# A change to a kernel

A Trainium2 kernel in raw Bass for eight cores. Each change is traced through the code before it is run; then its result is given, and at the end why.

## The inputs

The reference program's inputs, by name, type and shape, before any split over the cores:

~~~text
L0_attn_x: float32 [4, 1024, 256]
L0_attn_Wq: float32 [256, 256]
L0_attn_bq: float32 [256]
L0_attn_Wk: float32 [256, 256]
L0_attn_bk: float32 [256]
L0_attn_Wv: float32 [256, 256]
L0_attn_bv: float32 [256]
L0_attn_W1: float32 [256, 256]
L0_attn_b1: float32 [256]
L0_attn_W2: float32 [1024, 256]
L0_attn_b2: float32 [1024]
L0_attn_W3: float32 [256, 1024]
L0_attn_b3: float32 [256]
L0_ffn_Wq: float32 [256, 256]
L0_ffn_Wk: float32 [256, 256]
L0_ffn_Wv: float32 [256, 256]
L0_ffn_Wo: float32 [256, 256]
L0_ffn_g1: float32 [256]
L0_ffn_b1: float32 [256]
L0_ffn_g2: float32 [256]
L0_ffn_b2: float32 [256]
L0_ffn_Wg: float32 [256, 8]
L0_ffn_W1: float32 [8, 256, 128]
L0_ffn_W2: float32 [8, 128, 256]
~~~

## The kernel

This version passes the check below. Parts that the changes do not touch are left out, as marked.

~~~python
import math
from contextlib import ExitStack
import concourse.bass as bass
from concourse import mybir
ACT = mybir.ActivationFunctionType
ALU = mybir.AluOpType
AX = mybir.AxisListType
F32 = mybir.dt.float32
F32R = mybir.dt.float32r
BF16 = mybir.dt.bfloat16
U32 = mybir.dt.uint32
CORES = 8
P = 128
NB, S, D = 4, 1024, 256
HID = 1024
NH, DK = 16, 16
NE, EH = 8, 128
T = S // P
K = D // P
HALF = 512
C = S // HALF
TH = T // C
M2 = HID // P
LN_EPS = 1e-5
NORM_FLOOR = 1e-24
PARTS = 2
NPOS = 3
STACK = NPOS * DK
SHIFT_ROWS = 2
ROWS = 64
RING = 10
SLOTS = 4
VW = 32
QUARTER = HALF // 4
class LayerNorm:
    def __init__(self, sb, nc, name, mhalf, groups, once=None, twice=0):
        tiles, self.groups, self.mhalf = groups[-1].stop, groups, mhalf
        self.columns = [[0] * (g < (len(groups) if once is None else once)) + [1] * (g < twice)
                        for g in range(len(groups))]
        self.stats = sb(f"{name}_stats", [P, tiles, 6])
        self.mean_var = sb(f"{name}_mean_var", [P, tiles, 2])
        self.spread = sb(f"{name}_spread", [P, tiles, 2 if twice else 1])
        self.rstd = sb(f"{name}_rstd", [P, tiles, 2 if twice else 1])
        self.stats_done = nc.alloc_semaphore(f"{name}_stats_done")
        self.moments_done = nc.alloc_semaphore(f"{name}_moments_done")
        self.spread_done = nc.alloc_semaphore(f"{name}_spread_done")
        self.rstd_ready = nc.alloc_semaphore(f"{name}_rstd_ready")
    def tile_stats(self, dve, t, src):
        dve.bn_stats(self.stats[:, t, :], src).then_inc(self.stats_done, 1)
    def moments(self, dve, g):
        some = self.groups[g]
        dve.wait_ge(self.stats_done, some.stop)
        for t in some:
            dve.bn_aggr(self.mean_var[:, t, :], self.stats[:, t, :]).then_inc(self.moments_done, 1)
        dve.wait_ge(self.moments_done, some.stop)
        tiles = slice(some.start, some.stop)
        for u in self.columns[g]:
            scale, add = ((1.0, LN_EPS), (1.0 + LN_EPS, LN_EPS * LN_EPS))[u]
            dve.tensor_scalar(self.spread[:, tiles, u], self.mean_var[:, tiles, 1], scale, add, ALU.mult, ALU.add)\
                .then_inc(self.spread_done, 1)
    def roots(self, pool, g):
        some, columns = self.groups[g], self.columns[g]
        tiles, factors = slice(some.start, some.stop), slice(columns[0], columns[-1] + 1)
        pool.wait_ge(self.spread_done, sum(len(c) for c in self.columns[:g + 1]))
        pool.tensor_tensor(self.rstd[:, tiles, factors], self.spread[:, tiles, factors],
                           self.mhalf[:, 0:len(some) * len(columns)].rearrange("p (t u) -> p t u", u=len(columns)),
                           ALU.pow).then_inc(self.rstd_ready, 1)
    def wait_roots(self, eng, g):
        eng.wait_ge(self.rstd_ready, g + 1)
    def normalise(self, dve, t, dst, src, factor=0):
        return dve.tensor_scalar(dst, src, self.mean_var[:, t, 0:1], self.rstd[:, t, factor:factor + 1],
                                 ALU.subtract, ALU.mult)
def three_products(pe, out, w, m, first, last):
    pe.matmul(out, w[0], m[0], start=first, stop=False)
    pe.matmul(out, w[0], m[1], start=False, stop=False)
    return pe.matmul(out, w[1], m[0], start=False, stop=last)
def build(nc, a, out):
    with ExitStack() as ctx:
        def sb(name, shape, dt=F32):
            return ctx.enter_context(nc.sbuf_tensor(name, shape, dt))
        size = {F32: 4, F32R: 4, BF16: 2}
        def region(*layers):
            held, buffers = [], []
            for layer in layers:
                held.append(sum(math.prod(shape[1:]) * size[dt] for _, shape, dt in layer))
            for layer in layers[:-1]:
                with ExitStack() as layer_ctx:
                    buffers += [layer_ctx.enter_context(nc.sbuf_tensor(*buffer)) for buffer in layer]
            buffers += [sb(*buffer) for buffer in layers[-1]]
            if held[-1] < max(held):
                sb(f"{layers[-1][0][0]}_room", [P, (max(held) - held[-1]) // 4])
            return buffers
        def weight_pair(name, shape):
            hi = sb(f"{name}_hi", shape, F32R)
            lo, raw = region([(f"{name}_lo", shape, F32R)], [(f"{name}_raw", shape, F32)])
            return (hi, lo), raw
        def flat(buffer):
            return buffer[:, :, :].rearrange("p a b -> p (a b)")
        def semaphore(name):
            return nc.alloc_semaphore(name)
# ... lines 101 to 158 left out
        banks = ctx.enter_context(nc.psum_tensor("banks", [P, 8, HALF], F32))
        X, Y = 0, 4
# ... lines 161 to 177 left out
        loaded = {n: semaphore(f"{n}_loaded") for n in weights if n != "WqkT"}
        wqk_loaded = [semaphore(f"wqk_loaded{k}") for k in range(K)]
        turn = {n: i for i, n in enumerate(loaded)}
        first_hi_cut, first_cut = semaphore("wqk_hi_cut"), semaphore("wqk_cut")
        hi_cut, later_cut = (semaphore(f"weights_{n}") for n in ("hi_cut", "later_cut"))
        def load_weights(eng, n):
            eng.dma_start(weights[n][2][:, :, :], a[n].rearrange("(k p) n -> p k n", p=P))\
                .then_inc(loaded[n], 16)
        def cut_weights_hi(act, n):
            hi, lo, raw = weights[n]
            act.wait_ge(loaded[n], 16)
            act.activation(hi[:, :, :], raw[:, :, :], ACT.Copy).then_inc(hi_cut, 1)
        def cut_weights_lo(eng, n):
            hi, lo, raw = weights[n]
            eng.wait_ge(hi_cut, turn[n] + 1)
            eng.tensor_tensor(lo[:, :, :], raw[:, :, :], hi[:, :, :].bitcast(F32), ALU.subtract)\
                .then_inc(later_cut, 1)
        def wait_weights(pe, n):
            pe.wait_ge(later_cut, turn[n] + 1)
        ident_zeroed, ident_ready = semaphore("ident_zeroed"), semaphore("ident_ready")
        consts, ones_set = semaphore("consts_loaded"), semaphore("v_ones_set")
        rows_loaded, rows_spread, rows_copied = (semaphore(f"bias_rows_{n}") for n in ("loaded", "spread", "copied"))
# ... lines 200 to 207 left out
        x_loaded = [semaphore(f"x_loaded{g}") for g in range(PAIRS)]
        x_normed = semaphore("x_normed")
        xT_ready, xT_hi, xT_lo = (semaphore(f"xT_{n}") for n in ("ready", "hi", "lo"))
        qk_ready, qk_biased = semaphore("qk_ready"), semaphore("qk_biased")
        squared, floored, rnorm_ready = semaphore("squared"), semaphore("floored"), semaphore("rnorm_ready")
        q_scaled = semaphore("q_scaled")
        v_ready, v_hi, v_lo = semaphore("v_ready"), semaphore("v_hi"), semaphore("v_lo")
        fold_ready, fold_hi, fold_lo = semaphore("fold_ready"), semaphore("fold_hi"), semaphore("fold_lo")
        w1_rows_loaded, moved = semaphore("w1_rows_loaded"), semaphore("b1_moved_steps")
        qkT_ready, qkT_hi, qkT_lo = (semaphore(f"qkT_{n}") for n in ("ready", "hi", "lo"))
        tile_ready, f32_done = semaphore("tile_ready"), semaphore("f32_done")
        hi_done, lo_done = semaphore("hi_done"), semaphore("lo_done")
        o_ready, den_inverted, o_done = semaphore("o_ready"), semaphore("den_inverted"), semaphore("o_done")
        h3_ready, h3_biased, h3_normed = semaphore("h3_ready"), semaphore("h3_biased"), semaphore("h3_normed")
        x1_done = semaphore("x1_done")
        prepared, rows_zeroed = semaphore("buffers_prepared"), semaphore("last_rows_zeroed")
        wo_last_loaded, last_ready = semaphore("wo_last_loaded"), semaphore("last_heads_ready")
        wo_added, last_added = semaphore("wo_added"), semaphore("last_heads_added")
        last_scaled, last_part_added = semaphore("last_head_scaled"), semaphore("last_head_part_added")
        a_normed, z_done = semaphore("a_normed"), semaphore("z_done")
        unit_hi, rest_done, again_done = semaphore("unit_hi"), semaphore("rest_done"), semaphore("unit_again")
        unit_ready = semaphore("unit_ready")
        av_ready, av_copied, vh_ready = semaphore("av_ready"), semaphore("av_copied"), semaphore("vh_ready")
        q_loaded = [semaphore(f"q_loaded{n}") for n in range(SLOTS)]
        k_loaded = [semaphore(f"k_loaded{n}") for n in range(SLOTS)]
        shift_loaded = [semaphore(f"shift_loaded{n}") for n in range(SLOTS)]
        max_ready, max_read = semaphore("max_ready"), semaphore("max_read")
        shift_hi_done, shift_cut = semaphore("shift_hi_done"), semaphore("shift_cut")
        negated_done = semaphore("negated_done")
        st_ready, exp_done, pv_done = semaphore("st_ready"), semaphore("exp_done"), semaphore("pv_done")
        o_copied = semaphore("o_copied")
        inv_done = semaphore("inv_done")
        aoT_ready = semaphore("aoT_ready")
        aoT_hi, aoT_lo = semaphore("aoT_hi"), semaphore("aoT_lo")
        wo_ready, m_normed = semaphore("wo_ready"), semaphore("m_normed")
        xfT_ready, xf_done, xf_hi, xf_lo = (semaphore(f"xf_{n}") for n in ("ready", "done", "hi", "lo"))
        gate_ready, choose, gap_exp_done = semaphore("gate_ready"), semaphore("choose"), semaphore("gap_exp_done")
        up_ready, up_hi, up_lo = semaphore("up_ready"), semaphore("up_hi"), semaphore("up_lo")
        down_ready, y_summed, y_normed = semaphore("down_ready"), semaphore("y_summed"), semaphore("y_normed")
        part_scaled, part_added = semaphore("part_scaled"), semaphore("part_added")
        out_done, out_stored = semaphore("out_done"), semaphore("out_stored")
        CUT_P = [0, T]
        CUT_H1 = [2 * T, 2 * T + K + M2]
        CUT_H2 = [2 * T + K, 2 * T + 2 * K + M2]
        CUT_A = 2 * (T + K + M2)
        def bank_of(n):
            if n < 2 * T:
                return X + n % 4
            for c in range(C):
                if CUT_H1[c] <= n < CUT_H1[c] + K:
                    return Y + n - CUT_H1[c]
            return Y + (n - CUT_H2[0]) % 4 if n < CUT_H1[1] else X + (n - CUT_H2[1]) % 4
        AX_BANK = (X, Y + 2)
        UNITS = ((1, 0, 0, 2), (1, 1, 0, 3), (0, 0, 0, 0), (0, 1, 0, 1), (1, 0, 1, 2), (1, 1, 1, 3))
        EARLY_UNITS = 4
        AV_BANK = (4, 5, 0, 1)
        AGAIN_AT = (1, 2)
        def unit_block(n, at):
            which, m, c, _ = UNITS[n]
            return key_blocks[c][:, NPOS * m + at, :] if which else query_blocks[m][:, at, :]
        ST, ST_BANKS, PV = 4, 3, 7
        DIRECT = 2
        WO_BANK, LAST_BANK = 2, ((1, 6, 2, 0), (5, 3, 1, 6))
        GATE_BANK, UP_BANK, DOWN_BANK, FINAL_BANK = 6, (7, 0, 1), (2, 4), (7, 0, 1, 4)
        def last_out(n, t):
            return banks[:, LAST_BANK[n][t], 0:D]
# ... lines 274 to 286 left out
        TURNS = list(max_bank_turns())
        STEP = {turn: n + 1 for n, turn in enumerate(TURNS)}
        READ = {turn: n + 1 for n, turn in enumerate(t for t in TURNS if t[0] != "maxima")}
        LATE_BANK = {STEP["head", NH - 3]: 3, STEP["head", NH - 2]: 0, STEP["head", NH - 1]: 4}
        def max_bank(step):
            return LATE_BANK.get(step, 2 * ((step - 1) % 2))
        def wait_turn(eng, step):
            turn = TURNS[step - 1]
            if turn[0] == "maxima":
                eng.wait_ge(negated_done, turn[1] + 1)
            else:
                eng.wait_ge(max_read, READ[turn])
        def key_tile(s):
            return s // 2 + TH * (s % 2)
        def group_rows(g, many):
            return slice(ROWS * g, ROWS * g + many)
# ... lines 303 to 307 left out
            def load_keys(j, c):
                m, row, to = j // (NH // K), DK * (j % (NH // K)), ROWS * c
                sp.dma_start(k_stack[to:to + STACK, j % SLOTS, :].bitcast(F32),
                             key_blocks[c][row:row + DK, NPOS * m:NPOS * m + NPOS, :].bitcast(F32))\
                    .then_inc(k_loaded[j % SLOTS], 16)
            def load_queries(j):
                m, row = j // (NH // K), DK * (j % (NH // K))
                for g in range(2):
                    sp.dma_start(q_stack[ROWS * g:ROWS * g + STACK, j % SLOTS, :].bitcast(F32),
                                 query_blocks[m][row:row + DK, :, :].bitcast(F32)).then_inc(q_loaded[j % SLOTS], 16)
            def load_shift(j):
                sp.wait_ge(negated_done, j + 1)
                for g in range(2):
                    row = ROWS * g + STACK
                    sp.dma_start(q_stack[row:row + SHIFT_ROWS, j % SLOTS, :].bitcast(F32), negated[:, j % 2, :].bitcast(F32))\
                        .then_inc(shift_loaded[j % SLOTS], 16)
            def load_rows(g):
                two = slice(pairs[g].start, pairs[g].stop)
                sp.dma_start(x_in[:, two, :], xb[:, two, :]).then_inc(x_loaded[g], 16)
# ... lines 327 to 346 left out
            def wait_unit(n):
                sp.wait_ge(rest_done, n + 1)
                sp.wait_ge(again_done, n + 1)
# ... lines 350 to 382 left out
        def _(pool):
            pool.memset(mhalf[:, :], -0.5).then_inc(ident_zeroed, 1)
            pool.memset(ident[:, :], 0.0).then_inc(ident_zeroed, 1)
            pool.wait_ge(ident_zeroed, 2)
            pool.affine_select(out=ident[:, :], in_=ident[:, :], compare_op=ALU.not_equal, fill=1.0, base=0,
                               pattern=[[-1, P]], channel_multiplier=1).then_inc(ident_ready, 1)
            pool.memset(ones_line[:, :], 1.0).then_inc(ident_ready, 1)
# ... lines 390 to 422 left out
            def cut_shift(j):
                parts = shift_parts[:, j % 2, :].rearrange("p (n t) -> p n t", n=SHIFT_ROWS)
                pool.wait_ge(max_read, READ["tile", j, TH - 1])
                if j >= 2:
                    pool.wait_ge(max_ready, STEP["maxima", j - 2])
                pool.tensor_copy(parts[:, 0, :], maxima[:, j % 2, :]).then_inc(shift_hi_done, 1)
                pool.wait_ge(shift_hi_done, j + 1)
                pool.tensor_tensor(parts[:, 1, :], maxima[:, j % 2, :], parts[:, 0, :].bitcast(F32), ALU.subtract)\
                    .then_inc(shift_cut, 1)
            def head_values(j):
                if j >= 2:
                    pool.wait_ge(pv_done, 4 * (j - 1))
                pool.tensor_copy(vh[:, j % 2, :, 0:DK], rows_v[:, :, DK * j:DK * j + DK]).then_inc(vh_ready, 1)
# ... lines 436 to 458 left out
        def _(act):
            def cut_hi(n, hi):
                act.wait_ge(f32_done, n + 1)
                act.activation(hi, f32[:, n % 2, :], ACT.Copy).then_inc(hi_done, 1)
            def make(n, bank, func, **kw):
                if n < CUT_A:
                    act.wait_ge(tile_ready, n + 1)
                if n >= 2:
                    act.wait_ge(lo_done, n - 1)
                act.activation(f32[:, n % 2, :], banks[:, bank, :], func, **kw).then_inc(f32_done, 1)
            def x_transposed_hi(c):
                for k in range(K):
                    act.wait_ge(xT_ready, K * c + k + 1)
                    act.activation(xT[0][:, k, HALF * c:HALF * c + HALF], banks[:, X + K * c + k, :], ACT.Copy)\
                        .then_inc(xT_hi, 1)
            def values_hi(n):
                act.wait_ge(v_ready, n + 1)
                act.activation(v[0][:, 2 * n:2 * n + 2, 0:D], banks[:, X + n, :].rearrange("p (u d) -> p u d", u=2),
                               ACT.Copy).then_inc(v_hi, 1)
            def qk_transposed_hi(tiles):
                for n in tiles:
                    which, c, k = 1 - n // (C * K), n // K % 2, n % K
                    act.wait_ge(qkT_ready, n + 1)
                    act.activation((qT, kT)[which][0][:, k, HALF * c:HALF * c + HALF], banks[:, Y + n % 4, :],
                                   ACT.Copy).then_inc(qkT_hi, 1)
            def scale_q(c):
                act.wait_ge(rnorm_ready, c + 1)
                for t in halves[c]:
                    act.activation(qk[:, t, 0:D], qk[:, t, 0:D], ACT.Copy, scale=rnorm[:, t, 0:1])\
                        .then_inc(q_scaled, 1)
            def probabilities(c, tiles):
                for kt in tiles:
                    n = CUT_P[c] + kt
                    make(n, bank_of(n), ACT.Exp, scale=rnorm[:, kt, 1:2])
                    cut_hi(n, wide[0][:, kt, :])
            def hidden_1(c):
                for m in range(K):
                    n = CUT_H1[c] + m
                    make(n, bank_of(n), ACT.Relu, bias=b1_moved[:, 1, m:m + 1])
                    cut_hi(n, h1T[0][:, m, :])
            def hidden_2(c):
                for m in range(M2):
                    n = CUT_H2[c] + m
                    make(n, bank_of(n), ACT.Relu, bias=b2_col[:, m:m + 1])
                    cut_hi(n, wide[0][:, m, :])
# ... lines 504 to 546 left out
            def attention_input(c):
                for k in range(K):
                    n = CUT_A + K * c + k
                    act.wait_ge(tile_ready, n + 1)
                    make(n, AX_BANK[c] + k, ACT.Identity, bias=col["b1"][:, k:k + 1], scale=col["g1"][:, k:k + 1])
                    cut_hi(n, axT[0][:, k, HALF * c:HALF * c + HALF])
            def unit_first(n):
                which, m, c, bank = UNITS[n]
                act.wait_ge(unit_ready, n + 1)
                act.activation(unit_block(n, 0), banks[:, bank, :], ACT.Copy,
                               scale=1.0 if which else DK ** -0.5).then_inc(unit_hi, 1)
            def values_copied(n):
                act.wait_ge(av_ready, n + 1)
                act.activation(rows_v[:, 2 * n:2 * n + 2, :],
                               banks[:, AV_BANK[n], :].rearrange("p (u d) -> p u d", u=2), ACT.Copy)\
                    .then_inc(av_copied, 1)
# ... lines 563 to 573 left out
            def exponential(j, s):
                n = T * j + s
                act.wait_ge(st_ready, n + 1)
                if n >= RING:
                    act.wait_ge(pv_done, (n - RING) // 2 + 1)
                act.activation(probs[:, n % RING, :], banks[:, ST + n % ST_BANKS, :], ACT.Exp).then_inc(exp_done, 1)
            def copy_shift(j):
                step = STEP["maxima", j]
                act.wait_ge(max_ready, step)
                if j >= 2:
                    act.wait_ge(shift_loaded[(j - 2) % SLOTS], 16 * 2 * ((j - 2) // SLOTS + 1))
                act.activation(negated[:, j % 2, :], banks[0:SHIFT_ROWS * TH, max_bank(step), 0:P], ACT.Copy,
                               scale=-1.0)\
                    .then_inc(negated_done, 1)
            def copy_o(j):
                act.wait_ge(pv_done, 4 * (j + 1))
                if j >= 2:
                    act.wait_ge(max_ready, STEP["head", j - 2])
                act.activation(o_out[:, j % 2, :], banks[:, PV, 0:QUARTER], ACT.Copy).then_inc(o_copied, 1)
            def attention_hi(k):
                act.wait_ge(aoT_ready, k + 1)
                act.activation(aoT[0][:, k, :], banks[:, k, :], ACT.Copy).then_inc(aoT_hi, 1)
# ... lines 596 to 618 left out
            def expert_hi(e):
                act.wait_ge(up_ready, e + 1)
                act.activation(hidden[0][:, e, :], banks[:, UP_BANK[e % 3], :], ACT.Relu).then_inc(up_hi, 1)
            def expert_scaled(e):
                act.wait_ge(down_ready, 2 * (e + 1))
                if e >= 2:
                    act.wait_ge(part_added, e - 1)
                for u in range(2):
                    act.activation(moe_part[:, e % 2, u, :], banks[:, DOWN_BANK[e % 2] + 1, D * u:D * u + D], ACT.Copy,
                                   scale=cw[:, 2 + u, e:e + 1]).then_inc(part_scaled, 1)
# ... lines 629 to 639 left out
            def cut_lo(n, hi, lo):
                dve.wait_ge(hi_done, n + 1)
                dve.tensor_tensor(lo, f32[:, n % 2, :], hi.bitcast(F32), ALU.subtract).then_inc(lo_done, 1)
            def cut_many(first, tiles, dst):
                for m in tiles:
                    cut_lo(first + m, dst[0][:, m, :], dst[1][:, m, :])
            def attention_rows(c):
                for t in halves[c]:
                    bank = banks[:, (Y, X)[c] + t % 4, :]
                    dve.wait_ge(o_ready, t + 1)
                    dve.reciprocal(rden[:, t:t + 1], bank[:, D:D + 1]).then_inc(den_inverted, 1)
                    dve.wait_ge(den_inverted, t + 1)
                    dve.tensor_scalar(tok[:, t, :], bank[:, 0:D], rden[:, t:t + 1], None, ALU.mult)\
                        .then_inc(o_done, 1)
            def values_lo(n):
                two = slice(2 * n, 2 * n + 2)
                dve.wait_ge(v_hi, n + 1)
                dve.tensor_tensor(v[1][:, two, 0:D], banks[:, X + n, :].rearrange("p (u d) -> p u d", u=2), v[0][:, two, 0:D].bitcast(F32),
                                  ALU.subtract).then_inc(v_lo, 1)
            def floor_norms(c):
                half = slice(TH * c, TH * c + TH)
                dve.wait_ge(squared, 2 * TH * (c + 1))
                dve.tensor_scalar(ssq_floor[:, half, :], ssq[:, half, :], NORM_FLOOR, None, ALU.max)\
                    .then_inc(floored, 1)
            def qk_transposed_lo(n):
                which, c, k = 1 - n // (C * K), n // K % 2, n % K
                half = slice(HALF * c, HALF * c + HALF)
                dst = (qT, kT)[which]
                dve.wait_ge(qkT_hi, n + 1)
                dve.tensor_tensor(dst[1][:, k, half], banks[:, Y + n % 4, :], dst[0][:, k, half].bitcast(F32),
                                  ALU.subtract).then_inc(qkT_lo, 1)
            def mlp_rows(c, tiles):
                for t in tiles:
                    dve.wait_ge(h3_ready, t + 1)
                    dve.tensor_tensor(tok[:, t, :], banks[:, (X, Y)[c] + t % 4, 0:D], b3_row[:, :], ALU.add)\
                        .then_inc(h3_biased, 1)
                    dve.wait_ge(h3_biased, t + 1)
                    ln_out.tile_stats(dve, t, tok[:, t, :])
            def first_residual(g):
                ln_out.wait_roots(dve, g)
                for t in pairs[g]:
                    ln_out.normalise(dve, t, tok[:, t, :], tok[:, t, :]).then_inc(h3_normed, 1)
                for t in pairs[g]:
                    dve.wait_ge(h3_normed, t + 1)
                    dve.tensor_tensor(tok[:, t, :], tok[:, t, :], x_in[:, t, :], ALU.add).then_inc(x1_done, 1)
                for t in pairs[g]:
                    dve.wait_ge(x1_done, t + 1)
                    ln_z.tile_stats(dve, t, tok[:, t, :])
                ln_z.moments(dve, g)
            def attention_input(g):
                ln_z.wait_roots(dve, g)
                for t in pairs[g]:
                    ln_z.normalise(dve, t, a_rows[:, t, :], tok[:, t, :], 1).then_inc(a_normed, 1)
            def attention_input_lo(c):
                for k in range(K):
                    half = slice(HALF * c, HALF * c + HALF)
                    cut_lo(CUT_A + K * c + k, axT[0][:, k, half], axT[1][:, k, half])
            def unit_rest(n):
                which, m, c, bank = UNITS[n]
                dve.wait_ge(unit_hi, n + 1)
                dve.scalar_tensor_tensor(out=unit_block(n, 2 - which), in0=banks[:, bank, :],
                                         scalar=1.0 if which else DK ** -0.5, in1=unit_block(n, 0).bitcast(F32),
                                         op0=ALU.mult, op1=ALU.subtract).then_inc(rest_done, 1)
            def input_moments(g):
                dve.wait_ge(x_loaded[g], 16)
                for t in pairs[g]:
                    ln_in.tile_stats(dve, t, x_in[:, t, :])
                ln_in.moments(dve, g)
            def input_rows(g):
                ln_in.wait_roots(dve, g)
                for t in pairs[g]:
                    ln_in.normalise(dve, t, xn[:, t, :], x_in[:, t, :]).then_inc(x_normed, 1)
            def x_transposed_lo(c):
                half = slice(HALF * c, HALF * c + HALF)
                for k in range(K):
                    dve.wait_ge(xT_hi, K * c + k + 1)
                    dve.tensor_tensor(xT[1][:, k, half], banks[:, X + K * c + k, :], xT[0][:, k, half].bitcast(F32),
                                      ALU.subtract).then_inc(xT_lo, 1)
# ... lines 718 to 796 left out
            def tile_maximum(j, q):
                step = STEP["tile", j, q]
                dve.wait_ge(max_ready, step)
                if q == 0 and j >= 2:
                    dve.wait_ge(shift_cut, j - 1)
                dve.tensor_reduce(maxima[:, j % 2, q:q + 1], banks[:, max_bank(step):max_bank(step) + 2, :],
                                  AX.XY, ALU.max).then_inc(max_read, 1)
            def divide_head(j):
                step = STEP["head", j]
                turned = banks[:, max_bank(step), 0:P].rearrange("p (u r) -> p u r", u=TH)
                dve.wait_ge(max_ready, step)
                if j >= NH - DIRECT:
                    dve.reciprocal(inv_sum[:, j % 2, :], turned[:, :, DK]).then_inc(max_read, 1)
                    return
                dve.reciprocal(inv_sum[:, j % 2, :], turned[:, :, DK]).then_inc(inv_done, 1)
                dve.wait_ge(inv_done, j + 1)
                dve.tensor_tensor(o_rows[:, :, DK * j:DK * j + DK], turned[:, :, 0:DK],
                                  inv_sum[:, j % 2, :].unsqueeze(2).to_broadcast([P, TH, DK]), ALU.mult)\
                    .then_inc(max_read, 1)
            def attention_lo(k):
                dve.wait_ge(aoT_hi, k + 1)
                dve.tensor_tensor(aoT[1][:, k, :], banks[:, k, :], aoT[0][:, k, :].bitcast(F32), ALU.subtract)\
                    .then_inc(aoT_lo, 1)
            def add_wo(k, two):
                rows = z[:, 2 * two:2 * two + 2, :]
                dve.wait_ge(wo_ready, 2 * k + two + 1)
                if k > 0:
                    dve.wait_ge(wo_added, two + 1)
                dve.tensor_tensor(rows, banks[:, WO_BANK + two, :].rearrange("p (t d) -> p t d", t=2), rows, ALU.add)\
                    .then_inc(wo_added, 1)
# ... lines 827 to 845 left out
            def last_head_row(n, t):
                dve.wait_ge(max_read, READ["head", NH - DIRECT + n])
                dve.wait_ge(last_ready, TH * n + t + 1)
                dve.wait_ge(*((wo_added, K + t // 2 + 1), (last_added, t + 1))[n])
                dve.scalar_tensor_tensor(out=z[:, t, :], in0=last_out(n, t),
                                         scalar=inv_sum[:, n, t:t + 1], in1=z[:, t, :], op0=ALU.mult, op1=ALU.add)\
                    .then_inc(last_added, 1)
# ... lines 853 to 873 left out
            def after(step):
                dve.wait_ge(choose, step)
            def step(instruction):
                instruction.then_inc(choose, 1)
            def expert_lo(e):
                dve.wait_ge(up_hi, e + 1)
                dve.scalar_tensor_tensor(out=hidden[1][:, e, :], in0=banks[:, UP_BANK[e % 3], :], scalar=0.0,
                                         in1=hidden[0][:, e, :].bitcast(F32), op0=ALU.max, op1=ALU.subtract)\
                    .then_inc(up_lo, 1)
# ... lines 883 to 897 left out
            step(dve.reciprocal(share[:, :, 0], gap_sum[:, :]))
            after(13)
            step(dve.tensor_tensor(share[:, :, 1], gap_exp[:, :], share[:, :, 0], ALU.mult))
            for u in range(2):
                step(dve.tensor_tensor(picked[:, u, :, :], lane[:, :, :],
                                       top_lane[:, :, u:u + 1].to_broadcast([P, TH, NE]), ALU.is_equal))
            after(16)
            for u in range(2):
                step(dve.tensor_tensor(weighted[:, u, :, :], picked[:, u, :, :],
                                       share[:, :, u:u + 1].to_broadcast([P, TH, NE]), ALU.mult))
            after(18)
            step(dve.tensor_tensor(cw[:, :, :], weighted[:, 0, :, :], weighted[:, 1, :, :], ALU.add))
            after(19)
            def expert_row(e, t, bank, column, ready):
                dve.wait_ge(down_ready, ready)
                if e > 0:
                    dve.wait_ge(y_summed, 2 * (e - 1) + min(t, 1) + 1)
                if t >= 2:
                    dve.wait_ge(part_added, e)
                dve.scalar_tensor_tensor(out=y_rows[:, t, :], in0=banks[:, bank, column:column + D],
                                         scalar=cw[:, t, e:e + 1], in1=(y_rows if e else z)[:, t, :],
                                         op0=ALU.mult, op1=ALU.add).then_inc(y_summed, 1)
            expert_lo(1)
            expert_lo(2)
            for e in range(NE - 1):
                for t in range(2):
                    expert_row(e, t, DOWN_BANK[e % 2], D * t, 2 * e + 1)
                if e + 3 < NE:
                    expert_lo(e + 3)
            def output_moments(t):
                expert_row(NE - 1, t, FINAL_BANK[t], 0, 2 * (NE - 1) + t + 1)
                dve.wait_ge(y_summed, 2 * (NE - 1) + t + 1)
                ln_o.tile_stats(dve, t, y_rows[:, t, :])
                ln_o.moments(dve, t)
            def output_rows(t):
                ln_o.wait_roots(dve, t)
                ln_o.normalise(dve, t, y_rows[:, t, :], y_rows[:, t, :]).then_inc(y_normed, 1)
                dve.wait_ge(y_normed, t + 1)
                dve.tensor_tensor(y_rows[:, t, :], y_rows[:, t, :], tok[:, t, :], ALU.add).then_inc(out_done, 1)
            for t in range(TH):
                output_moments(t)
                if t > 0:
                    output_rows(t - 1)
            output_rows(TH - 1)
        @block.tensor
        def _(pe):
            def values(n):
                for u in range(2):
                    t = 2 * n + u
                    pe.wait_ge(fold_lo, 1)
                    for k in range(K):
                        mm = three_products(pe, banks[:, X + n, D * u:D * u + D],
                                            [w[:, k, P * t:P * t + P] for w in xT], [m[:, k, :] for m in wv],
                                            k == 0, k == K - 1)
                mm.then_inc(v_ready, 1)
            def transpose_qk(tiles):
                for n in tiles:
                    which, c, k = 1 - n // (C * K), n // K % 2, n % K
                    if n == 0:
                        pe.wait_ge(qk_biased, T)
                    if which == 0:
                        pe.wait_ge(q_scaled, TH * (c + 1))
                    if n >= 4:
                        pe.wait_ge(qkT_lo, n - 3)
                    for q in range(TH):
                        mm = pe.transpose(banks[:, Y + n % 4, P * q:P * q + P],
                                          qk[:, TH * c + q, D * which + P * k:D * which + P * k + P], ident[:, :])
                    mm.then_inc(qkT_ready, 1)
            def fold_values():
                wait_weights(pe, "Wv")
                wait_weights(pe, "W1T")
                for m in range(K):
                    for k in range(K):
                        mm = three_products(pe, banks[:, X, D * m:D * m + D], [w[:, k, P * m:P * m + P] for w in wv],
                                            [o[:, k, :] for o in w1], k == 0, k == K - 1)
                mm.then_inc(fold_ready, 1)
            def scores(c, tiles):
                for kt in tiles:
                    n = CUT_P[c] + kt
                    if n >= 4:
                        pe.wait_ge(f32_done, n - 3)
                    if n < 4:
                        pe.wait_ge(v_lo, n + 1)
                    if kt == 0:
                        pe.wait_ge(qkT_lo, C * K + K * (c + 1))
                    for k in range(K):
                        mm = three_products(pe, banks[:, bank_of(n), :], [w[:, k, P * kt:P * kt + P] for w in kT],
                                            [m[:, k, HALF * c:HALF * c + HALF] for m in qT], k == 0, k == K - 1)
                    mm.then_inc(tile_ready, 1)
            def attend(c):
                for t in halves[c]:
                    bank, q = banks[:, (Y, X)[c] + t % 4, 0:D + 2], t % TH
                    if t == 0:
                        pe.wait_ge(ones_set, 2)
                        pe.wait_ge(v_lo, T // 2)
                        pe.wait_ge(qkT_lo, 4 * K)
                    if t == TH:
                        pe.wait_ge(f32_done, 2 * T)
                    for kt in range(T):
                        if q == 0:
                            pe.wait_ge(lo_done, CUT_P[c] + kt + 1)
                        mm = three_products(pe, bank, [w[:, kt, P * q:P * q + P] for w in wide],
                                            [m[:, kt, :] for m in v], kt == 0, kt == T - 1)
                    mm.then_inc(o_ready, 1)
            def transpose_o(c):
                pe.wait_ge(o_done, TH * (c + 1))
                for k in range(K):
                    if c == 1:
                        pe.wait_ge(f32_done, CUT_H2[0] + 4 + k + 1)
                    for q in range(TH):
                        mm = pe.transpose(banks[:, Y + k, P * q:P * q + P], tok[:, TH * c + q, P * k:P * k + P],
                                          ident[:, :])
                    mm.then_inc(tile_ready, 1)
            def hidden_2(c):
                wait_weights(pe, "W2T")
                for m in range(M2):
                    n = CUT_H2[c] + m
                    if m == 0 and c == 0:
                        pe.wait_ge(f32_done, CUT_H1[0] + K)
                    if m < 4 and c == 1:
                        pe.wait_ge(h3_biased, m + 1)
                    if m >= 4:
                        pe.wait_ge(f32_done, n - 3)
                    for k in range(K):
                        pe.wait_ge(lo_done, CUT_H1[c] + k + 1)
                        mm = three_products(pe, banks[:, bank_of(n), :], [w[:, k, P * m:P * m + P] for w in w2],
                                            [h[:, k, :] for h in h1T], k == 0, k == K - 1)
                    mm.then_inc(tile_ready, 1)
            def mlp_out(c, tiles):
                wait_weights(pe, "W3T")
                for t in tiles:
                    bank, q = banks[:, (X, Y)[c] + t % 4, 0:D], t % TH
                    if t == 0:
                        pe.wait_ge(o_done, T)
                    if t == TH:
                        pe.wait_ge(f32_done, CUT_H1[1] + K)
                    for m in range(M2):
                        if q == 0:
                            pe.wait_ge(lo_done, CUT_H2[c] + m + 1)
                        mm = three_products(pe, bank, [h[:, m, P * q:P * q + P] for h in wide],
                                            [w[:, m, :] for w in w3], m == 0, m == M2 - 1)
                    mm.then_inc(h3_ready, 1)
            WARM = (14, 2, 3, 8)
            pe.wait_ge(ident_ready, 1)
            def transpose_x(c, many):
                for q in range(TH):
                    t = TH * c + q
                    if q == 2:
                        keep_warm(Y, many)
                    pe.wait_ge(x_normed, t + 1)
                    for k in range(K):
                        mm = pe.transpose(banks[:, X + K * c + k, P * q:P * q + P], xn[:, t, P * k:P * k + P], ident[:, :])
                        if q == TH - 1:
                            mm.then_inc(xT_ready, 1)
            def keep_warm(bank, many):
                for _ in range(many):
                    pe.transpose(banks[:, bank, 0:P], ident[:, :], ident[:, :])
            keep_warm(Y, WARM[0])
            pe.wait_ge(ident_ready, 2)
            pe.wait_ge(rows_loaded, 16)
            for n in range(2):
                mm = pe.matmul(banks[:, Y + 2 + n, :], ones_line[:, :], bias_line[:, HALF * n:HALF * n + HALF],
                               start=True, stop=True)
            mm.then_inc(rows_spread, 1)
            keep_warm(Y, WARM[1])
            transpose_x(0, WARM[2])
            keep_warm(Y, WARM[3])
            for t in range(T):
                if t == TH:
                    transpose_x(1, 0)
                    fold_values()
                if t == 2:
                    pe.wait_ge(rows_copied, 3)
                if t >= 4:
                    pe.wait_ge(qk_biased, t - 3)
                for k in range(K):
                    if t == 0:
                        pe.wait_ge(first_cut, k + 1)
                    if t % TH == 0:
                        pe.wait_ge(xT_lo, K * (t // TH) + k + 1)
                    mm = three_products(pe, banks[:, Y + t % 4, :], [w[:, k, P * t:P * t + P] for w in xT],
                                        [m[:, k, :] for m in wqk], k == 0, k == K - 1)
                mm.then_inc(qk_ready, 1)
            values(0)
            transpose_qk(range(2 * K))
            values(1)
            values(2)
            values(3)
            transpose_qk(range(2 * K, 3 * K))
            scores(0, range(T // 2))
            transpose_qk(range(3 * K, 4 * K))
            scores(0, range(T // 2, T))
            attend(0)
            scores(1, range(T))
            transpose_o(0)
            attend(1)
            hidden_2(0)
            transpose_o(1)
            mlp_out(0, range(TH))
            hidden_2(1)
            FILL_ROWS, FILL_LOADS, FILL_MAXIMA, FILL_TAIL = (8, 3), 6, 3, (14, 3, 5)
            def fill(bank, many):
                for _ in range(many):
                    pe.matmul(banks[:, bank, :], uqk[0][:, 0, 0:P], uqk[0][:, 1, :], start=True, stop=True)
            def attention_input(c):
                for q in range(TH):
                    t = TH * c + q
                    if c == 1 and q >= 2:
                        fill(Y, FILL_ROWS[q - 2])
                    pe.wait_ge(a_normed, t + 1)
                    if c == 1 and q == 0:
                        pe.wait_ge(h3_biased, T)
                    for k in range(K):
                        mm = pe.transpose(banks[:, AX_BANK[c] + k, P * q:P * q + P], a_rows[:, t, P * k:P * k + P],
                                          ident[:, :])
                        if q == TH - 1:
                            mm.then_inc(tile_ready, 1)
            def project_unit(n):
                which, m, c, bank = UNITS[n]
                pe.wait_ge(lo_done, CUT_A + K * (c + 1))
                if n >= EARLY_UNITS:
                    pe.wait_ge(rest_done, n - EARLY_UNITS + 1)
                first = D * which + P * m
                for k in range(K):
                    mm = three_products(pe, banks[:, bank, :], [w[:, k, first:first + P] for w in uqk],
                                        [x[:, k, HALF * c:HALF * c + HALF] for x in axT], k == 0, k == K - 1)
                mm.then_inc(unit_ready, 1)
            def project_values(n):
                if AV_BANK[n] >= Y:
                    pe.wait_ge(h3_biased, TH + n + 1)
                else:
                    pe.wait_ge(rest_done, n + 1)
                for u in range(2):
                    t = 2 * n + u
                    for k in range(K):
                        mm = three_products(pe, banks[:, AV_BANK[n], D * u:D * u + D],
                                            [w[:, k, P * t:P * t + P] for w in axT], [m[:, k, :] for m in uv],
                                            k == 0, k == K - 1)
                mm.then_inc(av_ready, 1)
            mlp_out(1, (4,))
            attention_input(0)
            mlp_out(1, (5, 6, 7))
            wait_weights(pe, "Uqk")
            wait_weights(pe, "Uv")
            for n in range(EARLY_UNITS):
                project_unit(n)
            attention_input(1)
            project_values(0)
            project_values(1)
            project_unit(4)
            project_unit(5)
            project_values(2)
            project_values(3)
            def max_tile(j, q):
                step, slot = STEP["tile", j, q], j % SLOTS
                if q == 0:
                    pe.wait_ge(q_loaded[slot], 16 * 2 * (j // SLOTS + 1))
                    pe.wait_ge(k_loaded[slot], 16 * C * (j // SLOTS + 1))
                if step <= 2:
                    pe.wait_ge((av_copied, rest_done)[step - 1], (T // 2, len(UNITS))[step - 1])
                else:
                    wait_turn(pe, step - 2)
                for g in range(2):
                    rows = group_rows(g, STACK)
                    mm = pe.matmul(banks[:, max_bank(step) + g, :], q_stack[rows, slot, P * q:P * q + P],
                                   k_stack[rows, slot, :], start=True, stop=True)
                mm.then_inc(max_ready, 1)
            def transpose_maxima(j):
                step = STEP["maxima", j]
                wait_turn(pe, step - 2)
                pe.wait_ge(shift_cut, j + 1)
                pe.transpose(banks[0:SHIFT_ROWS * TH, max_bank(step), 0:P], shift_parts[:, j % 2, :].bitcast(F32), ident[:, :])\
                    .then_inc(max_ready, 1)
            def transposed_scores(j, s):
                n, slot, rows, column = T * j + s, j % SLOTS, group_rows(s % 2, STACK + SHIFT_ROWS), P * (s // 2)
                if s == 0:
                    pe.wait_ge(shift_loaded[slot], 16 * 2 * (j // SLOTS + 1))
                if n >= ST_BANKS:
                    pe.wait_ge(exp_done, n - ST_BANKS + 1)
                pe.matmul(banks[:, ST + n % ST_BANKS, :], k_stack[rows, slot, column:column + P], q_stack[rows, slot, :],
                          start=True, stop=True).then_inc(st_ready, 1)
            def weigh_values(j, s):
                pe.wait_ge(exp_done, T * j + s + 1)
                if s == 0:
                    pe.wait_ge(vh_ready, j + 1)
                    if j > 0:
                        pe.wait_ge(o_copied, j)
                for u in range(4):
                    mm = pe.matmul(banks[VW * u:VW * u + VW, PV, 0:QUARTER], vh[:, j % 2, key_tile(s), :],
                                   probs[:, (T * j + s) % RING, QUARTER * u:QUARTER * u + QUARTER],
                                   start=s == 0, stop=s == T - 1)
                if s % 2 == 1:
                    mm.then_inc(pv_done, 1)
            def transpose_head(j):
                step = STEP["head", j]
                pe.wait_ge(o_copied, j + 1)
                wait_turn(pe, step - 2)
                pe.transpose(banks[:, max_bank(step), 0:P], o_out[:, j % 2, :], ident[:, :]).then_inc(max_ready, 1)
            def last_head(n):
                pe.wait_ge(wo_last_loaded, 16 * TH)
                for u in range(TH):
                    if (n, u) == (0, 1):
                        pe.wait_ge(exp_done, NH * T - 2)
                    if (n, u) == (0, 2):
                        pe.wait_ge(wo_added, K + 1)
                    if (n, u) == (0, 3):
                        pe.wait_ge(max_read, READ["head", NH - DIRECT])
                    if n == 1 and u >= 2:
                        pe.wait_ge(last_added, u - 1)
                    pe.matmul(last_out(n, u), o_out[VW * u:VW * u + DK, n, :], wo_last[VW * u:VW * u + DK, n, 0:D],
                              start=True, stop=True).then_inc(last_ready, 1)
            def wo_rows(k, two):
                pe.wait_ge(aoT_lo, k + 1)
                if k > 0:
                    pe.wait_ge(wo_added, two + 1)
                for t in (2 * two, 2 * two + 1):
                    mm = three_products(pe, banks[:, WO_BANK + two, D * (t % 2):D * (t % 2) + D],
                                        [w[:, k, P * t:P * t + P] for w in aoT], [m[:, k, :] for m in uo],
                                        True, True)
                mm.then_inc(wo_ready, 1)
            def transpose_o_rows(k):
                for u in range(TH):
                    mm = pe.transpose(banks[:, k, P * u:P * u + P], o_rows[:, u, P * k:P * k + P], ident[:, :])
                mm.then_inc(aoT_ready, 1)
            fill(PV, FILL_LOADS)
            for q in range(TH):
                max_tile(0, q)
                fill(PV, FILL_MAXIMA)
            transpose_maxima(0)
            for q in range(TH):
                max_tile(1, q)
                fill(PV, FILL_MAXIMA)
            pe.wait_ge(prepared, 4)
            for j in range(NH):
                more = j + 2 < NH
                for i in range(T // 2):
                    transposed_scores(j, 2 * i)
                    transposed_scores(j, 2 * i + 1)
                    if i == 1 and j + 1 < NH:
                        transpose_maxima(j + 1)
                    if i == 3 and j > 0:
                        transpose_head(j - 1)
                    if more:
                        max_tile(j + 2, i)
                    for s in (2 * i - 4, 2 * i - 3):
                        if s >= 0:
                            weigh_values(j, s)
                        elif j > 0:
                            weigh_values(j - 1, T + s)
                    if (j, i) == (NH - 2, 2):
                        pe.wait_ge(negated_done, NH)
                        transpose_o_rows(0)
                    if (j, i) == (NH - 2, 3):
                        wait_weights(pe, "Uo")
                        wo_rows(0, 0)
                    if (j, i) == (NH - 1, 0):
                        pe.wait_ge(rows_zeroed, 1)
                        pe.wait_ge(max_read, READ["head", NH - 3])
                        transpose_o_rows(1)
                        wo_rows(0, 1)
                    if (j, i) == (NH - 1, 2):
                        wo_rows(1, 0)
                    if (j, i) == (NH - 1, 3):
                        wo_rows(1, 1)
            last_head(0)
            for s in range(T - 4, T):
                weigh_values(NH - 1, s)
            pe.wait_ge(exp_done, NH * T)
            transpose_head(NH - 1)
            pe.wait_ge(wo_added, 2 * K)
            last_head(1)
            fill(PV, FILL_TAIL[0])
            for q in range(TH):
                if q == 2:
                    fill(PV, FILL_TAIL[1])
                pe.wait_ge(m_normed, q + 1)
                for k in range(K):
                    mm = pe.transpose(banks[:, k, P * q:P * q + P], m_rows[:, q, P * k:P * k + P], ident[:, :])
                    if q == TH - 1:
                        mm.then_inc(xfT_ready, 1)
            fill(PV, FILL_TAIL[2])
            pe.wait_ge(xf_done, K)
            for t in range(TH):
                for k in range(K):
                    mm = pe.matmul(banks[:, GATE_BANK, NE * t:NE * t + NE], xf32[:, k, P * t:P * t + P], wg[:, k, :],
                                   start=k == 0, stop=k == K - 1)
            mm.then_inc(gate_ready, 1)
            def expert_up(e):
                if e >= 3:
                    pe.wait_ge(up_lo, e - 2)
                for k in range(K):
                    mm = three_products(pe, banks[:, UP_BANK[e % 3], :], [w[:, k, EH * e:EH * e + EH] for w in u1],
                                        [m[:, k, :] for m in xfT], k == 0, k == K - 1)
                mm.then_inc(up_ready, 1)
            def expert_down(e):
                pe.wait_ge(up_lo, e + 1)
                if e >= 2:
                    pe.wait_ge(y_summed, 2 * (e - 1))
                    pe.wait_ge(part_scaled, 2 * (e - 1))
                for t in range(TH):
                    bank, column = ((DOWN_BANK[e % 2] + t // 2, D * (t % 2)), (FINAL_BANK[t], 0))[e == NE - 1]
                    mm = three_products(pe, banks[:, bank, column:column + D], [h[:, e, P * t:P * t + P] for h in hidden],
                                        [w[:, e, :] for w in u2], True, True)
                    if t % 2 == 1 or e == NE - 1:
                        mm.then_inc(down_ready, 1)
            wait_weights(pe, "U1")
            pe.wait_ge(xf_lo, K)
            for e in range(3):
                expert_up(e)
            wait_weights(pe, "U2")
            for e in range(NE):
                expert_down(e)
                if e + 3 < NE:
                    expert_up(e + 3)
def layout(inputs):
    import numpy as np
    a = {n.removeprefix("L0_attn_"): np.asarray(v) for n, v in inputs.items() if n.startswith("L0_attn_")}
    f = {n.removeprefix("L0_ffn_"): np.asarray(v) for n, v in inputs.items() if n.startswith("L0_ffn_")}
    arrays = {"WqkT": np.concatenate([a["Wq"].T, a["Wk"].T], axis=1)}
    arrays |= {f"W{n}T": a[f"W{n}"].T for n in "123"} | {n: a[n] for n in ("Wv", "W1")}
    arrays["bias_line"] = np.concatenate([a[n] for n in ("bq", "bk", "bv", "b3")]).reshape(1, -1)
    arrays |= {"Uqk": np.concatenate([f["Wq"], f["Wk"]], axis=1), "Uv": f["Wv"], "Uo": f["Wo"], "Ug": f["Wg"]}
    arrays |= {"U1": f["W1"].transpose(1, 0, 2).reshape(D, -1), "U2": f["W2"].reshape(-1, D)}
    arrays["columns"] = np.concatenate([v.reshape(-1, P).T for v in (a["b1"], a["b2"], f["g1"], f["b1"], f["g2"], f["b2"])],
                                       axis=1)
    return {n: np.ascontiguousarray(v) for n, v in arrays.items()}, a["x"]
def kernel(**inputs):
    import numpy as np
    import concourse.bacc as bacc
    from concourse.bass_utils import run_bass_kernel_spmd
    nc = bacc.Bacc("TRN2", target_bir_lowering=False, num_devices=CORES)
    shared, x = layout(inputs)
    shapes = {n: v.shape for n, v in shared.items()} | {"x": (S, D)}
    aps = {n: nc.dram_tensor(f"in_{n}", shape, F32, kind="ExternalInput").ap() for n, shape in shapes.items()}
    out = nc.dram_tensor("out", [HALF, D], F32, kind="ExternalOutput").ap()
    build(nc, aps, out)
    maps = []
    for core in range(CORES):
        b, c = divmod(core, C)
        own_first = np.concatenate([x[b, HALF * c:], x[b, :HALF * c]])
        maps.append({f"in_{n}": v for n, v in shared.items()} | {"in_x": np.ascontiguousarray(own_first)})
    run = run_bass_kernel_spmd(nc, maps, core_ids=list(range(CORES)))
    return np.stack([np.concatenate([run.results[C * b + c]["out"] for c in range(C)]) for b in range(NB)])
~~~

## The check

Each version is built for the chip and then run in the instruction-level simulator with its race detector on. The run must end, and the outputs must be finite and agree with the reference within bounds. A version can fail by a data race, a semaphore race, a deadlock, NaN or inf, wrong values, a read of memory that it has not written, or a refusal by the build. The simulator fills memory that was never written with NaN and refuses most reads of bytes that still belong to an earlier tile. The race detector takes semaphore waits and drains, with what follows from them, as order. Queue order serves between TensorE's matmuls and transposes, except in the row-tile case below; on another engine it does not order a compute instruction's write after an earlier compute instruction's read, whatever the distance. It also counts as data races, when nothing orders them, two engines on one PSUM bank and 32-partition quadrant, reads included; two matmuls from different row tiles of one tiling mode into one bank and quadrant; and two Pool instructions in which different Q7 cores both read or both write the same 16 partitions, the cores being counted from each operand's start partition. A wait on an engine's compute instruction covers its earlier compute instructions. Most reads of SBUF or PSUM bytes last written under another tensor's name are refused, padding included.

## Change 1, to the kernel above

~~~diff
--- before.py
+++ after.py
@@ -1095,7 +1095,7 @@
             transpose_o(1)
             mlp_out(0, range(TH))
             hidden_2(1)
-            FILL_ROWS, FILL_LOADS, FILL_MAXIMA, FILL_TAIL = (8, 3), 6, 3, (14, 3, 5)
+            FILL_ROWS, FILL_LOADS, FILL_MAXIMA, FILL_TURN, FILL_TAIL = (8, 3), 8, 3, 5, (14, 3, 5)
             def fill(bank, many):
                 for _ in range(many):
                     pe.matmul(banks[:, bank, :], uqk[0][:, 0, 0:P], uqk[0][:, 1, :], start=True, stop=True)
@@ -1219,14 +1219,15 @@
                 for u in range(TH):
                     mm = pe.transpose(banks[:, k, P * u:P * u + P], o_rows[:, u, P * k:P * k + P], ident[:, :])
                 mm.then_inc(aoT_ready, 1)
-            fill(PV, FILL_LOADS)
+            fill(ST + 2, FILL_LOADS)
             for q in range(TH):
                 max_tile(0, q)
-                fill(PV, FILL_MAXIMA)
+                fill(ST + 2, FILL_MAXIMA)
+            fill(ST + 2, FILL_TURN)
             transpose_maxima(0)
             for q in range(TH):
                 max_tile(1, q)
-                fill(PV, FILL_MAXIMA)
+                fill(ST + 2, FILL_MAXIMA)
             pe.wait_ge(prepared, 4)
             for j in range(NH):
                 more = j + 2 < NH
~~~

### Trace

1. Hunk by hunk.
 - Hunk 1: the constants tuple gains `FILL_TURN` = 5, and `FILL_LOADS` goes from 6 to 8.
 - Hunk 2: the fills before and between the tiles of heads 0 and 1 move from `PV` = bank 7 to `ST + 2` = bank 6. Five fills are added between `max_tile(0, 3)` and `transpose_maxima(0)`.
 - The `FILL_TAIL` fills keep `PV`. No semaphore changes.

2. Names and operands. Five names on the left meet five values: `(8, 3)`, 8, 3, 5, `(14, 3, 5)`. `FILL_ROWS[q - 2]` and `FILL_TAIL[0..2]` still index as before. A fill writes `banks[:, 6, :]`, 512 fp32 values, exactly one bank. Its operands are `uqk[0][:, 0, 0:P]` and `uqk[0][:, 1, :]`, guarded by the earlier `wait_weights(pe, "Uqk")`. The added fills therefore read bytes that the old ones already read in the same stretch of the queue.

3. Earlier holders of bank 6. `mlp_out(1, ...)` uses `Y + t % 4`, so t = 6 lands in bank 6 and DVE reads it before `h3_biased`. `attention_input(1)` waits `h3_biased, T`, which is 8, before it writes. That function then uses `AX_BANK[1] + k` = 6 and 7. ACT reads bank 6 in `make` for n = CUT_A + 2 and bank 7 for n = CUT_A + 3. Can the first fill meet the ACT read of bank 6? `project_unit(4)` has c = 1 and waits `lo_done` for CUT_A + 4. That count follows `hi_done`, which follows `f32_done` of the same n, and the increment rides on the reading activation itself. The fills come after project_unit(4) on PE, so the answer is no.

4. Other writers and readers before the fills. The units use banks 2, 3, 0, 1, 2, 3 and `AV_BANK` is 4, 5, 0, 1. None touches bank 6.

5. Readers while the fills run.
 - `tile_maximum` reads `max_bank(step)` and the next bank. Early steps give 0 or 2, so banks 0 to 3. `LATE_BANK` belongs to heads 13 to 15.
 - `copy_shift` reads bank 0 or 2 as well.
 - `max_bank_turns` is partly left out, but any early step still gives 0 or 2.
 - `exponential(0, 2)` is the first reader of bank 6 (4 + 2 % 3). It waits `st_ready` 3, raised by the matmul of n = 2, which follows every fill in the queue. Exponentials 0 and 1 read banks 4 and 5.
 The Trainium skill's PSUM page makes any two engines on one bank and quadrant a collision. No pair exists here.

6. Fill against the scores in bank 6. The last fill after `max_tile(1, 3)` precedes `transposed_scores(0, 2)`, with no wait between them that covers it for certain. The fill contracts 128 rows. The scores use rows 0 to 49, a 64-row tile, for s = 2. Is that a collision of row tiles? The condition is two writes from different row tiles of one tiling mode, as the PSUM page words it too. A full-array matmul has one row tile and is another mode. The TensorE page adds that matmuls start and complete in program order. The write-write pair is ordered, and the later data remains.
 The next user of bank 6 is n = 5 from rows 64 to 113, which is a different row tile of the same mode as n = 2. It waits `exp_done` 3, so the reader of n = 2 has finished. That closes independently of the fills.

7. Written bits. Each fill has `start=True`, and so does every `transposed_scores`. The n = 2 matmul writes 128 partitions by 512 columns, so it clears and overwrites the whole bank. No accumulation group is open in bank 6 during the fills, because maxima tiles go to banks 0 to 3 and `weigh_values` to bank 7.

8. Does bank 7 miss its fills? `weigh_values(0, 0)` starts with `start=s == 0` on all four 32-partition column tiles, columns 0 to 127. `copy_o` reads exactly `banks[:, PV, 0:QUARTER]`, all written. The old ACT read of bank 7, n = CUT_A + 3, is covered by the same `lo_done` CUT_A + 4. Nothing read the fills' values in bank 7.

9. The added `FILL_TURN`. Its neighbours are the three fills after `max_tile(0, 3)` and `transpose_maxima(0)`, which waits `shift_cut` 1. The shift chain starts from `max_ready` of tile (0, 3), already incremented on its matmul. Five more matmuls carry no wait, so they delay and cannot block. No count changes, because fills increment nothing.

10. Late uses of bank 6. `LAST_BANK` and `GATE_BANK` = 6 come after all scores, far behind these fills, and their waits (`exp_done` NH * T - 2 for the first) are untouched. The tail fills still use bank 7, as before.

11. Weighing. The riskiest new access is the first fill into bank 6 against ACT's read of attention input n = CUT_A + 2, closed by `pe.wait_ge(lo_done, CUT_A + K * (c + 1))` in project_unit(4). The second is the unsynchronised fill-to-score write in bank 6, across tiling modes and in queue order. No fault is found, and the version is expected to pass.

Verdict before the run: it passes the check (chance of passing: 94 in 100).

### Result

The version passed the check. It also gave the right result on a Trainium2 chip.

## Why change 1 passed

A near version failed with a data race:

~~~text
PsumBankConflict: PSUM bank conflict (core 0): PE WRITE(banks) and the earlier Activation READ(banks) both use PSUM bank 4, partitions 0-31, and nothing orders them: the earlier instruction is Activation instruction #140 and engine PE is only synchronized with Activation instructions through #139.
Prior Instruction I-761 : ACT Activation wait:S[av_ready]>=1 out=[dt.float32@rows_v_set:[[2048, 128], [1, 512]]] in=[dt.float32@banks_set+2048:[[4096, 128], [1, 512]], 0, 1, 0] func=ActivationFunctionType.Copy  update:S[av_copied]++1
[cut]
~~~

From that version to this one:

~~~diff
--- before.py
+++ after.py
@@ -1220,13 +1220,13 @@
                     mm = pe.transpose(banks[:, k, P * u:P * u + P], o_rows[:, u, P * k:P * k + P], ident[:, :])
                 mm.then_inc(aoT_ready, 1)
-            fill(ST, FILL_LOADS)
+            fill(ST + 2, FILL_LOADS)
             for q in range(TH):
                 max_tile(0, q)
-                fill(ST, FILL_MAXIMA)
-            fill(ST, FILL_TURN)
+                fill(ST + 2, FILL_MAXIMA)
+            fill(ST + 2, FILL_TURN)
             transpose_maxima(0)
             for q in range(TH):
                 max_tile(1, q)
-                fill(ST, FILL_MAXIMA)
+                fill(ST + 2, FILL_MAXIMA)
             pe.wait_ge(prepared, 4)
             for j in range(NH):
~~~

The riskiest access is the first fill. It overwrites bank 6, which ACT read earlier, so a PE wait must cover that read. The last ACT reader is `make(n, AX_BANK[c] + k, ...)` with c = 1, k = 0, that is bank 6 and n = `CUT_A` + 2. Before the fills, `project_unit(4)` has c = 1 and runs `pe.wait_ge(lo_done, CUT_A + K * (c + 1))`, a wait for `CUT_A` + 4. That count follows `hi_done`, which follows the `f32_done` raised by the reading activation, so the read is over.

The near version filled `ST`, bank 4. `AV_BANK[0]` is also 4, and the message names its reader: an ACT copy waiting `av_ready` >= 1, input offset 2048 elements = 4 x 512, output `rows_v`. That is `values_copied(0)`. PE waits for `av_copied` to reach 4 (`T // 2`) only inside `max_tile` at step 1, after `fill(ST, FILL_LOADS)`. Hence PE was synchronised through #139 and not #140. Moving the fills to `ST + 2` leaves bank 4 alone.

Bank 6's first later reader, `exponential(0, 2)`, waits `st_ready` 3, raised by a matmul behind these fills. The deciding rule, no two engines on one PSUM bank and quadrant unordered, comes from the check, the message and the Trainium skill's PSUM page.

The trace in hindsight. Step 3 decides it: the wait for `CUT_A` + 4 in `project_unit(4)` covers the bank 6 read at `CUT_A` + 2. Step 4 lists `AV_BANK` as 4, 5, 0, 1 and so holds the fact that sinks the near version, though the trace had no need to draw it out.

Step 5 names `max_bank_turns` as partly left out; its claim about banks 0 to 3 rests on the printed `max_bank`. Step 6 leaves the fill-to-score write to queue order and to the two matmuls being in different tiling modes. The passing check and the right result on the chip agree with that for this pairing and settle nothing wider.

To carry over. When dummy matmuls move to another PSUM bank, find that bank's last ACT or DVE reader and confirm that a PE wait covering that read stands before the first dummy matmul, not in the function called after it.
